# A change to a kernel

A Trainium2 kernel in raw Bass. Each change is traced through the code before it is run; then its result is given, and at the end why.

## The inputs

From the reference program:

~~~python
kernel_name = 'mk_xattn_ffn_d1_seqx_r4_e16d03'
~~~

The reference program's inputs, by name, type and shape:

~~~text
x: float32 [4, 512, 512]
ctx_2048: float32 [4, 512, 512]
L0_ffn_w_router: float32 [512, 128]
L0_ffn_w_gate: float32 [512, 2048]
L0_ffn_w_up: float32 [512, 2048]
L0_ffn_w_down: float32 [256, 512]
L0_ffn_amplitudes: float32 [128, 8, 2]
L0_ffn_expert_scale: float32 [128]
L0_ffn_shared_w_gate: float32 [512, 512]
L0_ffn_shared_w_up: float32 [512, 512]
L0_ffn_shared_w_down: float32 [512, 512]
~~~

## The kernel

This version passes the check below. Parts that the changes do not touch are left out, as marked.

~~~python
from contextlib import ExitStack
import concourse.bass as bass
from concourse import mybir
ALU = mybir.AluOpType
ACT = mybir.ActivationFunctionType
AX = mybir.AxisListType
F32 = mybir.dt.float32
F16 = mybir.dt.float16
BF16 = mybir.dt.bfloat16
U32 = mybir.dt.uint32
I32 = mybir.dt.int32
ABSMAX = bass.bass_isa.ReduceOp.absmax
# ... lines 13 to 24 left out
class Chain:
    def __init__(self, eng, sem, per_tile, t):
        self.eng, self.sem, self.per_tile, self.base, self.n = eng, sem, per_tile, per_tile * t, 0
# ... lines 28 to 30 left out
    def sync(self, back=0):
        self.eng.wait_ge(self.sem, self.base + (self.n - back))
    def end(self):
        assert self.n == self.per_tile, (self.n, self.per_tile)
def settle(eng, passed):
    eng.sem_inc(passed, 1)
def wait_at(eng, sem, value):
    if value > 0:
        eng.wait_ge(sem, value)
def build(nc, x, ctx, w_router, w_gate, w_up, w_down, amplitudes, expert_scale,
          s_gate, s_up, s_down, out):
    B, S, D = x.shape
    E = w_router.shape[1]
    I = w_down.shape[0]
    K = w_gate.shape[1] // I
    TOPK = 4
    KC = D // P
    NB = S // P
    TILES = B * NB
    CW = 512
    KPC = CW // I
    PAIRS = K // KPC
    IS = s_gate.shape[1]
    HW = I + IS
# ... lines 55 to 61 stand in the diff
        return max([m for m in range(1, n) if SLOT[m] == SLOT[n]], default=None)
    def slot_uses(n):
        return len([m for m in range(1, n + 1) if SLOT[m] == SLOT[n]])
    x_t = x.rearrange("b s d -> (b s) d")
    ctx_t = ctx.rearrange("b s d -> (b s) d")
    out_t = out.rearrange("b s d -> (b s) d")
    with ExitStack() as stack:
# ... lines 69 to 73 left out
        wgu = [sb(f"gate_up_{h}", [P, 2 * (PAIRS + 1), KC, CW], F16) for h in ("hi", "lo")]
# ... lines 75 to 77 left out
        w_back = sb("w_back", [P, CHUNKS])
# ... lines 79 to 139 left out
        before = sb("before", [P, E])
        picked = sb("picked", [P, E])
        weight = sb("weight", [P, E])
        weight_sum = sb("weight_sum", [P, 1])
        denom = sb("denom", [P, 1])
        inv_denom = sb("inv_denom", [P, 1])
        weightT = sb("weightT", [P, P])
        coef = sb("coef", [P, 2, K])
        silu = sb("silu", [P, 2, CW])
        part = sb("part", [P, 2, CW])
        hid = sb("hid", [P, 2, HW])
# ... lines 151 to 164 left out
        up_ps = [bank("up0"), bank("up1")]
        turn_ps = [bank("turn0"), bank("turn1")]
        even_ps, odd_ps = bank("even"), bank("odd")
        turned = [t[:].bitcast(F16) for t in turn_ps]
        SIDE = HW // 2
# ... lines 170 to 179 left out
        w_summed, w_lane, w_hi_done, w_ready = sem("w_summed"), sem("w_lane"), sem("w_hi_done"), sem("w_ready")
# ... lines 181 to 184 left out
        turned0, kept0, turned1, kept1 = sem("turned0"), sem("kept0"), sem("turned1"), sem("kept1")
# ... lines 186 to 194 left out
        coef_full, coef_done = sem("coef_full"), sem("coef_done")
        gate_full, up_full, silu_done = sem("gate_full"), sem("up_full"), sem("silu_done")
        up_read, mix_acc = sem("up_read"), sem("mix_acc")
        hid_step, h_hi_done = sem("hid_step"), sem("h_hi_done")
        out_scaled = sem("out_scaled")
        down_full, down_read = sem("down_full"), sem("down_read")
# ... lines 201 to 236 stand in the diff
            if n == 0:
                return wr[h][:].rearrange("p c w -> p (c w)")
            if n == DOWN:
                return wd[h][:].rearrange("p c w -> p (c w)")
            return wgu[h][:, n - 1].rearrange("p c w -> p (c w)")
# ... lines 242 to 252 stand in the diff
            else:
                eng.wait_ge(stage_in[SLOT[n]], 16 * slot_uses(n) + (16 if n == DOWN else 0))
        def wait_ctx_rounded(eng, c):
            if c in (2, 3):
                eng.wait_ge(ctx_round_dve, CTX_ROUNDS * (c - 1))
            else:
                eng.wait_ge(ctx_round_pool, CTX_ROUNDS * (c + 1 if c < 2 else c - 1))
        block = stack.enter_context(nc.Block())
        @block.sync
        def _(sp):
# ... lines 263 to 271 left out
            def load_chunk(n):
# ... lines 273 to 282 left out
                def put(dst0, src):
                    kc = src.shape[0] // P
# ... lines 285 to 324 left out
            sp.wait_ge(stored[0], 16 * (TILES // 2))
            sp.wait_ge(stored[1], 16 * (TILES // 2))
        @block.gpsimd
        def _(pool):
# ... lines 329 to 336 left out
            def scale_ctx(c):
                pool.wait_ge(ctx_lane, CTX_LANE * (c // NB + 1))
                k = c % NB
                c4 = lambda a: a.rearrange("p (c n) -> p c n", c=KC)
                nc.gpsimd.tensor_tensor(c4(ctx_in[:, k]), c4(ctx_in[:, k]),
                                        ctx_mul[:, k].unsqueeze(2).to_broadcast([P, KC, P]), ALU.mult
                                        ).then_inc(ctx_scaled_pool, 1)
            def round_ctx(c):
# ... lines 345 to 349 left out
                if c >= 2:
                    pool.wait_ge(turned0, turn_of(HI, "ctx", c - 2) + 1)
                ch.did(nc.gpsimd.tensor_tensor(ctx_q[:, k % 2], ctx_in[:, k], ctx_m[:, k % 2], ALU.subtract))
                ch.end()
            def rstd_of(t):
                pool.wait_ge(stat_step, STAT_STEPS * (t + 1))
                nc.gpsimd.tensor_tensor(rstd[:], var[:], minus_half[:], ALU.pow).then_inc(rstd_done, 1)
            def round_x(t):
# ... lines 358 to 361 left out
                if t >= 1:
                    pool.wait_ge(turned1, turn_of(LO, "x", t - 1) + 1)
                ch.did(nc.gpsimd.tensor_tensor(x_q[:], x_v[:], x_m[:], ALU.subtract))
                ch.end()
            def rstd2_of(t):
                ch = Chain(pool, rstd2_done, RSTD_STEPS, t)
                pool.wait_ge(ln_step, LN_STEPS * t + 4)
                ch.did(nc.gpsimd.tensor_tensor(gain2[:], var2[:], minus_half[:], ALU.pow))
                ch.sync()
                ch.did(nc.gpsimd.tensor_tensor(shift2[:], neg_mean2[:], gain2[:], ALU.mult))
# ... lines 372 to 380 stand in the diff
                    return
                pool.wait_ge(mix_acc, done)
                nc.gpsimd.tensor_tensor(mixed, mixed, one, ALU.add).then_inc(mix_acc, 1)
                pool.wait_ge(mix_acc, done + 1)
                nc.gpsimd.tensor_tensor(mixed, mixed, two, ALU.add).then_inc(mix_acc, 1)
            pool.wait_ge(made, 6)
            rstd_of(0)
            round_ctx(0)
            round_ctx(1)
            round_x(0)
# ... lines 391 to 420 stand in the diff
            def sum_w(n):
                wait_staged(act, n)
                nc.scalar.activation(w_part(0, n).bitcast(BF16), w_staged(n), ACT.Abs,
                                     accum_out=w_max[:, n:n + 1]).then_inc(w_summed, 1)
            def scale_ctx(k):
                act.wait_ge(ctx_lane, CTX_LANE)
                for kc in range(KC):
                    part_k = ctx_in[:, k, kc * P:(kc + 1) * P]
                    ins = nc.scalar.activation(part_k, part_k, ACT.Copy, scale=ctx_mul[:, k, kc:kc + 1])
                ins.then_inc(ctx_scaled_act, 1)
            def split_w(n):
                wait_scale(act, n)
                nc.scalar.activation(w_part(0, n), w_staged(n), ACT.Copy, scale=w_scale[:, n:n + 1]
                                     ).then_inc(w_hi_done, 1)
            def keep_ctx(c):
                b, k = c // NB, c % NB
                act.wait_ge(turned0, turn_of(HI, "ctx", c) + 1)
                if c == NB:
                    wait_ready(act, DOWN)
                nc.scalar.copy(ctx_qT[:, b, :, k * P:(k + 1) * P],
                               turned[0].bitcast(BF16)[:, 0:KC * P].rearrange("p (c n) -> p c n", c=KC)
                               ).then_inc(kept0, 1)
            def norm1(t):
                act.wait_ge(rstd_done, t + 1)
                wait_at(act, xq_step, XQ_STEPS * (t - 1) + 5)
                nc.scalar.activation(y[:], x_in[:, t % 2, :], ACT.Identity, bias=neg_mean[:]).then_inc(y_done, 1)
                act.wait_ge(y_done, 2 * t + 1)
                nc.scalar.activation(y[:], y[:], ACT.Copy, scale=rstd[:]).then_inc(y_done, 1)
            def keep_x(t):
                act.wait_ge(turned1, turn_of(LO, "x", t) + 1)
                wait_at(act, att_full, KC * t)
                nc.scalar.copy(x_qT[:].rearrange("p c n -> p (c n)"), turned[1].bitcast(BF16)[:, 0:KC * P]
                               ).then_inc(kept1, 1)
            def norm2(t):
# ... lines 455 to 458 left out
                if t >= 1:
                    act.wait_ge(turned0, turn_of(HI, "z", t - 1) + 1)
                nc.scalar.activation(z[0][:], x2[:, t % 3, :], ACT.Identity, bias=shift2[:], scale=gain2[:]
                                     ).then_inc(z_hi_done, 1)
            def keep_z(t):
                for h, full, kept in ((HI, turned0, kept0), (LO, turned1, kept1)):
                    act.wait_ge(full, turn_of(h, "z", t) + 1)
                    nc.scalar.copy(zT[h][:, t % 2].rearrange("p c n -> p (c n)"), turned[h][:, 0:KC * P]
                                   ).then_inc(kept, 1)
            def exps(t):
                nc.scalar.preload_act_table(ACT.Exp)
                act.wait_ge(top_step, TOP_STEPS * t + 4)
                nc.scalar.activation(prob[:], logit[:], ACT.Exp, bias=neg_max[:], accum_out=prob_sum[:]
                                     ).then_inc(exp_done, 1)
                nc.scalar.preload_act_table(ACT.Silu)
            def keep_weight(t):
                act.wait_ge(weight_turned, t + 1)
                wait_at(act, coef_full, t)
                nc.scalar.copy(weightT[:], turn_ps[0][:, side]).then_inc(weightT_kept, 1)
            def silus(t, p):
                k = use(t, p)
                act.wait_ge(gate_full, k + 1)
                wait_at(act, up_read, k - 1)
                n = chunk(p)
                nc.scalar.activation(silu[:, k % 2, :], gate_ps[k % 2][:], ACT.Silu, scale=w_back[:, n:n + 1]
                                     ).then_inc(silu_done, 1)
            def abs_shared(t):
                act.wait_ge(up_read, use(t, -1) + 1)
                nc.scalar.activation(hid_abs[:], hid[:, t % 2, I:HW], ACT.Abs,
                                     accum_out=shared_sum[:, t % 2:t % 2 + 1]).then_inc(shared_abs, 1)
            def h_hi(t):
                act.wait_ge(hid_step, HID_STEPS * t + 5)
                if t >= 1:
                    act.wait_ge(turned0, turn_of(HI, "h", t - 1) + 1)
                nc.scalar.activation(hs[0][:], hid[:, t % 2, :], ACT.Copy, scale=hid_scale[:]
                                     ).then_inc(h_hi_done, 1)
            def keep_h(t, h):
                full, kept = ((turned0, kept0), (turned1, kept1))[h]
                act.wait_ge(full, turn_of(h, "h", t) + 1)
                wait_at(act, down_full, t)
                nc.scalar.copy(hT[h][:].rearrange("p c n -> p (c n)"), turned[h][:, 0:HW]).then_inc(kept, 1)
            norm1(0)
            sum_w(0)
# ... lines 502 to 555 stand in the diff
                h_hi(t - 1)
                keep_h(t - 1, HI)
# ... lines 558 to 566 stand in the diff
                    norm1(t + 2)
# ... lines 568 to 577 stand in the diff
                if front:
                    keep_weight(t + 1)
            h_hi(TILES - 1)
            keep_h(TILES - 1, HI)
            keep_h(TILES - 1, LO)
        @block.tensor
        def _(pe):
            HI_LO = ((0, 0), (0, 1), (1, 0))
            def bank_free(bank, kind, i):
                at = USES[bank].index((kind, i))
# ... lines 588 to 590 left out
                if was == "weight":
                    pe.wait_ge(weightT_kept, n + 1)
                elif was == "coef":
                    pe.wait_ge(coef_done, n + 1)
# ... lines 595 to 598 left out
                elif was == "flip_w":
                    pe.wait_ge(w_lane, W_LANE * n + 1)
                elif was == "spread_w":
                    pe.wait_ge(w_lane, W_LANE * (n + 1))
                else:
                    pe.wait_ge((kept0, kept1)[bank], turn_of(bank, was, n) + 1)
            def flip_ctx(b):
                pe.wait_ge(ctx_maxed, NB * (b + 1))
                bank_free(LO, "flip_ctx", b)
                nc.tensor.transpose(turn_ps[1][0:NB * KC, side], ctx_max[:], ident32[:]).then_inc(lane_flipped, 1)
            def spread_ctx(b):
                pe.wait_ge(ctx_lane, CTX_LANE * b + 2)
                bank_free(LO, "spread_ctx", b)
                n = NB * KC
                nc.tensor.matmul(turn_ps[1][:, SIDE:SIDE + n], ones[0:n, :], lane_diag[0:n, 0:n], start=True, stop=True
                                 ).then_inc(lane_spread, 1)
            def flip_w(g):
                first, end = GROUPS[g]
                pe.wait_ge(w_summed, end)
                bank_free(LO, "flip_w", g)
                nc.tensor.transpose(turn_ps[1][0:end - first, side], w_max[:, first:end], ident32[:]
                                    ).then_inc(lane_flipped, 1)
            def spread_w(g):
                first, end = GROUPS[g]
                n = end - first
                pe.wait_ge(w_lane, W_LANE * g + 4)
                bank_free(LO, "spread_w", g)
                nc.tensor.matmul(turn_ps[1][:, SIDE:SIDE + n], ones[0:n, :], lane_diag[0:n, 0:n], start=True, stop=True
                                 ).then_inc(lane_spread, 1)
            def turn_ctx(c):
# ... lines 629 to 631 left out
                for kc in range(KC):
                    cols = slice(kc * P, (kc + 1) * P)
                    mm = nc.tensor.transpose(ps[:, cols], ctx_q[:, c % 2, cols], identb[:])
                mm.then_inc(turned0, 1)
            def turn_x(t):
                pe.wait_ge(x_round, X_ROUNDS * (t + 1))
                bank_free(LO, "x", t)
                ps = turned[1].bitcast(BF16)
                for kc in range(KC):
                    mm = nc.tensor.transpose(ps[:, kc * P:(kc + 1) * P], x_q[:, kc * P:(kc + 1) * P], identb[:])
                mm.then_inc(turned1, 1)
            def attend(t, kc):
                if kc == 0:
                    pe.wait_ge(kept1, turn_of(LO, "x", t) + 1)
                    pe.wait_ge(kept0, turn_of(HI, "ctx", t // NB * NB + NB - 1) + 1)
                    wait_at(pe, down_read, t - 2)
                elif kc == 1:
                    wait_at(pe, top_step, TOP_STEPS * (t - 1) + 1 if t else 0)
                else:
                    pe.wait_ge(att_step, ATT_STEPS * t + (kc - 1) * NB)
# ... lines 652 to 654 left out
            def turn_z(t, h):
# ... lines 656 to 661 left out
                for kc in range(KC):
                    mm = nc.tensor.transpose(turned[h][:, kc * P:(kc + 1) * P],
                                             z[h][:, kc * P:(kc + 1) * P], ident16[:])
                mm.then_inc((turned0, turned1)[h], 1)
            def route(t):
                pe.wait_ge(kept0, turn_of(HI, "z", t) + 1)
                pe.wait_ge(kept1, turn_of(LO, "z", t) + 1)
# ... lines 669 to 672 left out
                for kc in range(KC):
                    for a, w in HI_LO:
                        mm = nc.tensor.matmul(odd_ps[:, 0:E], zT[a][:, t % 2, kc, :], wr[w][:, kc, :],
                                              start=(n == 0), stop=(n == 3 * KC - 1))
                        n += 1
                mm.then_inc(logit_full, 1)
            def pair(t, p, between={}):
                k, n = use(t, p), chunk(p)
                for i, (ps, full) in enumerate(((gate_ps[k % 2], gate_full), (up_ps[k % 2], up_full))):
                    m = 0
                    for kc in range(KC):
                        if KC * i + kc in between:
                            between[KC * i + kc]()
                        if kc == 0:
# ... lines 687 to 689 left out
                        for a, w in HI_LO:
                            mm = nc.tensor.matmul(ps[:], zT[a][:, t % 2, kc, :], wgu[w][:, n - 1 + i, kc, :],
# ... lines 692 to 694 left out
            def turn_h(t, h):
                if h == HI:
                    pe.wait_ge(h_hi_done, t + 1)
                    bank_free(HI, "h", t)
                else:
                    pe.wait_ge(hid_step, HID_STEPS * (t + 1))
# ... lines 701 to 705 left out
            def turn_weight(t):
                pe.wait_ge(top_step, TOP_STEPS * (t + 1) - 2)
                bank_free(HI, "weight", t)
                nc.tensor.transpose(turn_ps[0][:, side], weight[:], ident32[:]).then_inc(weight_turned, 1)
            def coefs(t):
                pe.wait_ge(weightT_kept, t + 1)
                bank_free(HI, "coef", t)
                if t == 0:
                    pe.wait_ge(mix_step, MIX_STEPS)
                nc.tensor.matmul(turn_ps[0][:, SIDE:SIDE + K], weightT[:], mix[:], start=True, stop=True
                                 ).then_inc(coef_full, 1)
            def down(t):
                if t == 0:
                    wait_ready(pe, DOWN)
# ... lines 720 to 724 left out
                for a, w in HI_LO:
                    if w == 0:
                        pe.wait_ge((kept0, kept1)[a], turn_of(a, "h", t) + 1)
# ... lines 728 to 734 left out
            flip_ctx(0)
            spread_ctx(0)
            turn_ctx(0)
            turn_ctx(1)
            turn_x(0)
            turn_ctx(2)
            flip_w(0)
            turn_ctx(3)
# ... lines 743 to 802 stand in the diff
            down(TILES - 1)
        @block.vector
        def _(dve):
            def max_ctx(c):
                k = c % NB
                dve.wait_ge(ctx_loaded[k], 16 * (c // NB + 1))
                nc.vector.tensor_reduce(ctx_max[:, k * KC:(k + 1) * KC], ctx_in[:, k, :].rearrange("p (c n) -> p c n", c=KC),
                                        AX.X, ALU.max, apply_absolute_value=True).then_inc(ctx_maxed, 1)
            def lane_ctx(b):
                n = NB * KC
                ch = Chain(dve, ctx_lane, CTX_LANE, b)
                dve.wait_ge(lane_flipped, LANES.index(("ctx", b)) + 1)
                ch.did(nc.vector.tensor_reduce(lane_top[0:n], turn_ps[1][0:n, side], AX.X, ALU.max))
# ... lines 816 to 818 left out
            def scales_ctx(ch, b):
                n = NB * KC
                rows = ctx_scale[:, b * NB:(b + 1) * NB, :].rearrange("p t c -> p (t c)")
                dve.wait_ge(lane_spread, LANES.index(("ctx", b)) + 1)
# ... lines 823 to 826 left out
            def scale_ctx(c):
# ... lines 828 to 838 left out
            def mask_ctx(c):
# ... lines 840 to 851 left out
            def round_ctx(c):
# ... lines 853 to 857 left out
                dve.wait_ge(turned0, turn_of(HI, "ctx", c - 2) + 1)
                ch.did(nc.vector.tensor_tensor(ctx_q[:, k % 2], ctx_in[:, k], ctx_m[:, k % 2], ALU.subtract))
                ch.end()
            def stats(t):
# ... lines 862 to 871 left out
            def quantise_x(t):
# ... lines 873 to 891 left out
            def attention(t, *kcs):
                dve.wait_ge(xq_step, XQ_STEPS * t + 4)
                for kc in kcs:
                    ch = Chain(dve, att_step, ATT_STEPS, t)
                    ch.n = kc * NB
                    dve.wait_ge(att_full, KC * t + (kc + 1))
                    ps = (even_ps, odd_ps)[kc % 2]
                    for nb in range(NB):
                        cols = slice(nb * P, (nb + 1) * P)
# ... lines 901 to 906 left out
            def stats2(t):
# ... lines 908 to 917 left out
            def z_lo(ch, t):
                dve.wait_ge(y2_done, t + 1)
                dve.wait_ge(z_hi_done, t + 1)
                if t >= 1:
                    dve.wait_ge(turned1, turn_of(LO, "z", t - 1) + 1)
                ch.did(nc.vector.tensor_tensor(z[1][:], y2[:], z[0][:], ALU.subtract))
                ch.end()
            def largest(t):
# ... lines 926 to 943 left out
            def pick(ch, t):
                ch.sync()
                dve.wait_ge(exp_done, t + 1)
                ch.did(nc.vector.scalar_tensor_tensor(weight[:], picked[:], 1.0, prob[:],
                                                      ALU.mult, ALU.mult, accum_out=weight_sum[:]))
                ch.sync()
                ch.did(nc.vector.scalar_tensor_tensor(denom[:], prob_sum[:], TOP_EPS, weight_sum[:],
                                                      ALU.mult, ALU.add))
                ch.sync()
                ch.did(nc.vector.reciprocal(inv_denom[:], denom[:]))
                ch.end()
# ... lines 955 to 971 stand in the diff
            def combine(t, p):
                k, n = use(t, p), chunk(p) + 1
                dve.wait_ge(up_full, k + 1)
                dve.wait_ge(silu_done, k + 1)
                if p < 0:
                    nc.vector.scalar_tensor_tensor(hid[:, t % 2, I:HW], up_ps[k % 2][:], w_back[:, n:n + 1],
# ... lines 978 to 989 stand in the diff
            def scale_h(t):
# ... lines 991 to 997 stand in the diff
                ch.did(nc.vector.tensor_scalar(hid_tmp[:], hid_max[:], shared_top[:], TO_2_14,
                                               ALU.max, ALU.mult))
                ch.sync()
# ... lines 1001 to 1005 left out
            def split_h(ch, t):
                dve.wait_ge(h_hi_done, t + 1)
                ch.sync()
                if t >= 1:
                    dve.wait_ge(turned1, turn_of(LO, "h", t - 1) + 1)
# ... lines 1011 to 1013 left out
            def finish(t):
# ... lines 1015 to 1019 left out
                nc.vector.scalar_tensor_tensor(y_out[:, t % 2, :], even_ps[:], out_scale[:], x2[:, t % 3, :],
                                               ALU.mult, ALU.add).then_inc(down_read, 1)
            def lane_w(g):
# ... lines 1023 to 1025 left out
                dve.wait_ge(lane_flipped, LANES.index(("w", g)) + 1)
# ... lines 1027 to 1033 left out
                ch.did(nc.vector.tensor_scalar(lane_diag[0:n, 0:n], ident32[0:n, 0:n], lane_unit[0:n], None, ALU.mult))
                return ch
            def scales_w(ch, g):
                first, end = GROUPS[g]
                one, ps = slice(first, end), turn_ps[1][:, SIDE:SIDE + end - first]
                dve.wait_ge(lane_spread, LANES.index(("w", g)) + 1)
                ch.did(nc.vector.reciprocal(w_scale[:, one], ps))
                ch.did(nc.vector.tensor_scalar(w_back[:, one], ps, 1.0 if first == DOWN else 1.0 / LN_GAIN, None, ALU.mult))
                ch.end()
# ... lines 1043 to 1049 stand in the diff
            def mixes():
                ch = Chain(dve, mix_step, MIX_STEPS, 0)
                dve.wait_ge(small_in, 32)
                ch.did(nc.vector.tensor_tensor(amp_sq[:], amp[:], amp[:], ALU.mult))
# ... lines 1054 to 1072 left out
            max_ctx(2)
            max_ctx(3)
            scales_ctx(lane_ctx(0), 0)
            scale_ctx(0)
            mask_ctx(0)
            scale_ctx(1)
            mask_ctx(1)
            quantise_x(0)
            mask_ctx(2)
            round_ctx(2)
            mask_ctx(3)
            round_ctx(3)
            scale_of_w(0)
# ... lines 1086 to 1138 stand in the diff
                split_h(hid_chain, s)
# ... lines 1140 to 1145 stand in the diff
                if ahead:
                    stats(t + 2)
                combine(t, 0)
# ... lines 1149 to 1170 stand in the diff
            split_h(scale_h(TILES - 1), TILES - 1)
            finish(TILES - 1)
_INS = ["x", "ctx_2048", "L0_ffn_w_router", "L0_ffn_w_gate", "L0_ffn_w_up", "L0_ffn_w_down",
        "L0_ffn_amplitudes", "L0_ffn_expert_scale", "L0_ffn_shared_w_gate", "L0_ffn_shared_w_up",
# ... lines 1175 to 1191 left out
~~~

## The check

Each version is built for the chip and then run in the instruction-level simulator with its race detector on. The run must end, and the outputs must be finite and agree with the reference within bounds. A version can fail by a data race, a semaphore race, a deadlock, NaN or inf, wrong values, a read of memory that it has not written, or a refusal by the build. The simulator fills memory that was never written with NaN and refuses most reads of bytes that still belong to an earlier tile.

## Change 1, to the kernel above

~~~diff
--- before.py
+++ after.py
@@ -55,7 +55,7 @@
     HC = HW // P
     CHUNKS = 2 + 2 * (PAIRS + 1)
     DOWN = CHUNKS - 1
-    GROUPS = [(0, 1)] + [(n, min(n + 2, CHUNKS)) for n in range(1, CHUNKS, 2)]
+    GROUPS = [(0, 3)] + [(n, min(n + 2, CHUNKS)) for n in range(3, CHUNKS, 2)]
     assert IS == CW and D == CW and E == P and NB == 4 and KPC == 2 and KC == 4
     SLOT = {1: 0, 2: 1, 3: 2, 4: 3, 5: 4, 6: 0, 7: 1, 8: 2, 9: 4, 10: 0, DOWN: 3}
     def slot_before(n):
@@ -201,36 +201,57 @@
         stored = [sem(f"stored{i}") for i in range(2)]
         CTX_LANE, CTX_MASKS, CTX_ROUNDS = 4, 2, 2
         STAT_STEPS, RSTD_STEPS, XQ_STEPS, X_ROUNDS, ATT_STEPS, LN_STEPS = 4, 2, 7, 2, 16, 5
-        TOP_STEPS, HID_STEPS, W_LANE, MIX_STEPS, MIX_ACC = 10, 6, 6, 6, 2 * PAIRS - 1
+        TOP_STEPS, HID_STEPS, W_LANE, MIX_STEPS = 10, 6, 6, 6
         HI, LO = 0, 1
         def lanes():
             out = [("ctx", 0)] + [("w", g) for g in range(len(GROUPS))]
             return out + [("ctx", b) for b in range(1, B)]
         LANES = lanes()
+        def ctx_turns(t):
+            j, b = t % NB, t // NB
+            c = (b + 1) * NB
+            if b + 1 >= B:
+                return [], []
+            if j == 1 and b > 0:
+                return [], [c, c + 1]
+            if j == 2:
+                return ([], [c + 2, c + 3]) if b > 0 else ([c, c + 1], [c + 2, c + 3])
+            return [], []
+        def ctx_lanes_in(t):
+            return t % NB == 0 and t > 0 and t // NB + 1 < B
         def uses0():
-            out = [("ctx", c) for c in range(NB)] + [("z", 0), ("weight", 0), ("coef", 0), ("z", 1), ("weight", 1)]
-            for t in range(1, TILES):
-                j, b, front = t % NB, t // NB, t + 1 < TILES
-                ctxs = [("ctx", (b + 1) * NB + k) for k in range(NB)] if j == 2 and b + 1 < B else []
-                out += [("coef", t), ("h", t - 1)] + ctxs[:2] + [("z", t + 1)] * front + ctxs[2:]
-                out += [("weight", t + 1)] * front
+            out = [("ctx", c) for c in range(NB)] + [("z", 0), ("weight", 0), ("coef", 0), ("z", 1), ("weight", 1), ("coef", 1)]
+            out += [("z", 2), ("weight", 2)]
+            for t in range(2, TILES):
+                front = t + 1 < TILES
+                early, late = ctx_turns(t)
+                out += [("coef", t)] + [("h", 0)] * (t == 2) + [("h", t - 1)] + [("ctx", c) for c in early]
+                out += [("z", t + 1)] * front + [("ctx", c) for c in late] + [("weight", t + 1)] * front
             return out + [("h", TILES - 1)]
         def uses1():
             def lane(what, i):
                 return [("flip_" + what, i), ("spread_" + what, i)]
-            out = lane("ctx", 0) + [("x", 0)] + lane("w", 0) + lane("w", 1) + lane("w", 2) + [("z", 0), ("x", 1)]
-            out += lane("w", 3) + lane("w", 4) + [("z", 1)] + lane("w", 5) + lane("w", 6)
-            for t in range(1, TILES):
-                j, b, front = t % NB, t // NB, t + 1 < TILES
-                ctxs = lane("ctx", b + 1) if j == 1 and b + 1 < B else []
-                out += [("x", t + 1)] * front + [("h", t - 1)] + ctxs[:1] + [("z", t + 1)] * front + ctxs[1:]
+            out = lane("ctx", 0) + [("x", 0)] + lane("w", 0) + [("z", 0), ("x", 1)] + lane("w", 1) + [("z", 1)]
+            out += lane("w", 2) + lane("w", 3) + [("x", 2)] + lane("w", 4) + lane("w", 5) + lane("ctx", 1) + [("z", 2)]
+            for t in range(2, TILES):
+                front = t + 1 < TILES
+                out += [("h", 0)] * (t == 2) + [("x", t + 1)] * front + [("h", t - 1)] + [("z", t + 1)] * front
+                if ctx_lanes_in(t):
+                    out += lane("ctx", t // NB + 1)
             return out + [("h", TILES - 1)]
         USES = [uses0(), uses1()]
         TURNS = [[use for use in uses if use[0] in ("ctx", "x", "z", "h")] for uses in USES]
         def turn_of(bank, kind, i):
             return TURNS[bank].index((kind, i))
+        PAIR_ORDER = [(t, p) for p in range(-1, PAIRS) for t in range(2)]
+        PAIR_ORDER += [(t, p) for t in range(2, TILES) for p in range(-1, PAIRS)]
+        MIX_ORDER = [(t, p) for t, p in PAIR_ORDER if p >= 0]
         def use(t, p):
-            return (PAIRS + 1) * t + (1 + p)
+            return PAIR_ORDER.index((t, p))
+        def mixed_at(t, p):
+            return MIX_ORDER.index((t, p))
+        def mix_count(n):
+            return sum(1 if p == 0 else 2 for t, p in MIX_ORDER[:n + 1])
         def chunk(p):
             return 1 + 2 * (p + 1)
         def w_part(h, n):
@@ -242,11 +263,13 @@
         def w_staged(n):
             width = KC * E if n == 0 else HC * D if n == DOWN else KC * CW
             return y_out[:, 1, :] if n == 0 else stage[SLOT[n]][:, 0:width]
+        SPLITS = [1, 2, 0] + list(range(3, CHUNKS))
+        LOWS = [1, 0, 2] + list(range(3, CHUNKS))
         def wait_scale(eng, n):
             group = [first <= n < end for first, end in GROUPS].index(True)
             eng.wait_ge(w_lane, W_LANE * (group + 1))
         def wait_ready(eng, n):
-            eng.wait_ge(w_ready, n + 1)
+            eng.wait_ge(w_ready, LOWS.index(n) + 1)
         def wait_staged(eng, n):
             if n == 0:
                 eng.wait_ge(router_in, 16)
@@ -372,9 +395,9 @@
                 ch.end()
             def mix_parts(t, p):
                 pool.wait_ge(up_read, use(t, p) + 1)
-                mixed = hid[:, t % 2, 0:I]
-                one, two = part[:, p % 2, 0:I], part[:, p % 2, I:CW]
-                done = MIX_ACC * t + max(2 * p - 1, 0)
+                mixed, n = hid[:, t % 2, 0:I], mixed_at(t, p)
+                one, two = part[:, n % 2, 0:I], part[:, n % 2, I:CW]
+                done = mix_count(n - 1)
                 if p == 0:
                     wait_at(pool, hid_step, HID_STEPS * (t - 1))
                     nc.gpsimd.tensor_tensor(mixed, one, two, ALU.add).then_inc(mix_acc, 1)
@@ -391,30 +414,52 @@
             rstd_of(1)
             rstd2_of(0)
             round_x(1)
-            for t in range(TILES):
-                j, b = t % NB, t // NB
-                front, ahead, more = t + 1 < TILES, t + 2 < TILES, b + 1 < B
-                ctxs = [(b + 1) * NB + k for k in range(NB)]
-                if t >= 1:
-                    mix_parts(t - 1, 3)
-                if j == 2 and more:
-                    round_ctx(ctxs[0])
-                    round_ctx(ctxs[1])
+            rstd2_of(1)
+            mix_parts(0, 0)
+            rstd_of(2)
+            mix_parts(1, 0)
+            round_x(2)
+            mix_parts(0, 1)
+            mix_parts(1, 1)
+            rstd2_of(2)
+            mix_parts(0, 2)
+            rstd_of(3)
+            mix_parts(1, 2)
+            round_x(3)
+            mix_parts(0, 3)
+            for c in range(NB, 2 * NB):
+                scale_ctx(c)
+            for t in range(2, TILES):
+                b = t // NB
+                front, ahead = t + 1 < TILES, t + 2 < TILES
+                early, late = ctx_turns(t)
+                mix_parts(t - 1, 3)
+                for c in early:
+                    round_ctx(c)
+                if t % NB == 1 and b + 1 < B:
+                    for c in range((b + 1) * NB, (b + 2) * NB):
+                        scale_ctx(c)
+                if t % NB == 2 and b > 0:
+                    for c in late[:1]:
+                        round_ctx(c)
                 if front:
                     rstd2_of(t + 1)
                 mix_parts(t, 0)
                 if ahead:
                     rstd_of(t + 2)
-                if j == 1 and more:
-                    for c in ctxs:
-                        scale_ctx(c)
-                if j == 2 and more:
-                    round_ctx(ctxs[2])
-                    round_ctx(ctxs[3])
+                if t % NB == 2 and b > 0:
+                    for c in late[1:]:
+                        round_ctx(c)
                 mix_parts(t, 1)
                 if ahead:
                     round_x(t + 2)
+                if t % NB == 1 or b == 0:
+                    for c in late[:1]:
+                        round_ctx(c)
                 mix_parts(t, 2)
+                if t % NB == 1 or b == 0:
+                    for c in late[1:]:
+                        round_ctx(c)
             mix_parts(TILES - 1, 3)
         @block.scalar
         def _(act):
@@ -502,54 +547,68 @@
             scale_ctx(2)
             scale_ctx(3)
             sum_w(1)
-            for c in range(2):
-                keep_ctx(c)
+            keep_ctx(0)
+            sum_w(2)
+            keep_ctx(1)
             keep_x(0)
-            for c in range(2, NB):
-                keep_ctx(c)
+            keep_ctx(2)
+            keep_ctx(3)
+            split_w(1)
+            norm1(1)
+            split_w(2)
             split_w(0)
-            sum_w(2)
-            split_w(1)
-            split_w(2)
-            norm1(1)
+            norm2(0)
             sum_w(3)
+            keep_z(0)
             sum_w(4)
-            norm2(0)
-            keep_z(0)
+            keep_x(1)
             split_w(3)
+            silus(0, -1)
             split_w(4)
             exps(0)
+            norm2(1)
+            abs_shared(0)
+            keep_z(1)
             sum_w(5)
-            silus(0, -1)
-            abs_shared(0)
+            keep_weight(0)
             sum_w(6)
-            keep_weight(0)
-            keep_x(1)
+            silus(1, -1)
             split_w(5)
+            exps(1)
+            abs_shared(1)
+            split_w(6)
+            norm1(2)
             silus(0, 0)
-            split_w(6)
             sum_w(7)
+            keep_weight(1)
             sum_w(8)
-            norm2(1)
+            silus(1, 0)
             split_w(7)
+            split_w(8)
+            keep_x(2)
             silus(0, 1)
-            split_w(8)
             sum_w(9)
-            keep_z(1)
             sum_w(10)
-            norm1(2)
+            silus(1, 1)
             split_w(9)
+            split_w(10)
             silus(0, 2)
-            split_w(10)
-            exps(1)
+            norm2(2)
             sum_w(DOWN)
+            norm1(3)
+            silus(1, 2)
+            split_w(DOWN)
             silus(0, 3)
-            split_w(DOWN)
-            keep_weight(1)
-            for t in range(1, TILES):
-                j, b = t % NB, t // NB
-                front, ahead, more = t + 1 < TILES, t + 2 < TILES, b + 1 < B
-                ctxs = [(b + 1) * NB + k for k in range(NB)]
+            keep_z(2)
+            exps(2)
+            silus(1, 3)
+            h_hi(0)
+            keep_weight(2)
+            keep_h(0, HI)
+            keep_h(0, LO)
+            for t in range(2, TILES):
+                front, ahead = t + 1 < TILES, t + 2 < TILES
+                early, late = ctx_turns(t)
                 if front:
                     keep_x(t + 1)
                 silus(t, -1)
@@ -558,9 +617,8 @@
                 silus(t, 0)
                 keep_h(t - 1, LO)
                 abs_shared(t)
-                if j == 2 and more:
-                    keep_ctx(ctxs[0])
-                    keep_ctx(ctxs[1])
+                for c in early:
+                    keep_ctx(c)
                 if front:
                     norm2(t + 1)
                 if ahead:
@@ -568,10 +626,16 @@
                 silus(t, 1)
                 if front:
                     keep_z(t + 1)
+                if t % NB == 2 and t > NB:
+                    for c in late[:1]:
+                        keep_ctx(c)
                 silus(t, 2)
-                if j == 2 and more:
-                    keep_ctx(ctxs[2])
-                    keep_ctx(ctxs[3])
+                if t % NB == 2 and t > NB:
+                    for c in late[1:]:
+                        keep_ctx(c)
+                else:
+                    for c in late:
+                        keep_ctx(c)
                 if front:
                     exps(t + 1)
                 silus(t, 3)
@@ -743,60 +807,57 @@
             spread_w(0)
             for kc in range(KC):
                 attend(0, kc)
-            flip_w(1)
-            spread_w(1)
-            flip_w(2)
-            spread_w(2)
             turn_z(0, HI)
             turn_z(0, LO)
-            route(0)
-            pair(0, -1)
+            pair(0, -1, {2: lambda: route(0), 4: lambda: turn_x(1), 6: lambda: flip_w(1)})
+            for kc in range(KC):
+                attend(1, kc)
+            spread_w(1)
             turn_weight(0)
             coefs(0)
-            turn_x(1)
-            flip_w(3)
-            spread_w(3)
-            pair(0, 0, {4: lambda: attend(1, 0), 5: lambda: attend(1, 1), 6: lambda: attend(1, 2)})
-            attend(1, 3)
-            flip_w(4)
-            spread_w(4)
-            pair(0, 1)
             turn_z(1, HI)
             turn_z(1, LO)
-            flip_w(5)
-            spread_w(5)
-            route(1)
-            pair(0, 2)
-            flip_w(6)
-            spread_w(6)
-            turn_weight(1)
-            pair(0, 3)
-            for t in range(1, TILES):
-                j, b, s, u = t % NB, t // NB, t - 1, t + 1
-                front, more = u < TILES, b + 1 < B
-                ctxs = [(b + 1) * NB + k for k in range(NB)]
-                early = {0: lambda: coefs(t), 2: lambda: turn_x(u), 6: lambda: attend(u, 0), 7: lambda: attend(u, 1)}
-                pair(t, -1, early if front else {0: lambda: coefs(t)})
+            pair(1, -1, {2: lambda: route(1), 6: lambda: flip_w(2)})
+            pair(0, 0, {1: lambda: spread_w(2), 2: lambda: turn_weight(1), 4: lambda: coefs(1)})
+            pair(1, 0, {6: lambda: flip_w(3)})
+            pair(0, 1, {1: lambda: spread_w(3), 5: lambda: turn_x(2), 6: lambda: attend(2, 0), 7: lambda: attend(2, 1)})
+            pair(1, 1, {1: lambda: attend(2, 2), 3: lambda: attend(2, 3), 6: lambda: flip_w(4)})
+            pair(0, 2, {1: lambda: spread_w(4)})
+            pair(1, 2, {6: lambda: flip_w(5)})
+            pair(0, 3, {1: lambda: spread_w(5), 5: lambda: flip_ctx(1)})
+            pair(1, 3, {1: lambda: spread_ctx(1), 2: lambda: turn_z(2, HI), 3: lambda: turn_z(2, LO), 5: lambda: route(2)})
+            turn_weight(2)
+            for t in range(2, TILES):
+                s, u = t - 1, t + 1
+                front, lanes_now = u < TILES, ctx_lanes_in(t)
+                early, late = ctx_turns(t)
+                if t == 2:
+                    pair(t, -1, {0: lambda: coefs(t), 1: lambda: turn_h(0, HI), 2: lambda: turn_h(0, LO), 4: lambda: down(0),
+                                 5: lambda: turn_x(u), 6: lambda: attend(u, 0), 7: lambda: attend(u, 1)})
+                elif front:
+                    pair(t, -1, {0: lambda: coefs(t), 2: lambda: turn_x(u), 6: lambda: attend(u, 0), 7: lambda: attend(u, 1)})
+                else:
+                    pair(t, -1, {0: lambda: coefs(t)})
                 pair(t, 0, {1: lambda: turn_h(s, HI), 2: lambda: attend(u, 2), 3: lambda: turn_h(s, LO),
                             6: lambda: attend(u, 3)} if front else
                            {1: lambda: turn_h(s, HI), 3: lambda: turn_h(s, LO)})
                 down(s)
-                if j == 1 and more:
-                    pair(t, 1, {6: lambda: flip_ctx(b + 1)})
-                elif j == 2 and more:
-                    pair(t, 1, {1: lambda: turn_ctx(ctxs[0]), 5: lambda: turn_ctx(ctxs[1])})
+                if early:
+                    pair(t, 1, {1: lambda: turn_ctx(early[0]), 5: lambda: turn_ctx(early[1])})
                 else:
                     pair(t, 1)
-                if front:
-                    pair(t, 2, {1: lambda: turn_z(u, HI), 2: lambda: turn_z(u, LO), 6: lambda: route(u)})
-                else:
-                    pair(t, 2)
                 third = {6: lambda: turn_weight(u)} if front else {}
-                if j == 1 and more:
-                    third[0] = lambda: spread_ctx(b + 1)
-                if j == 2 and more:
-                    third[1] = lambda: turn_ctx(ctxs[2])
-                    third[4] = lambda: turn_ctx(ctxs[3])
+                second = {1: lambda: turn_z(u, HI), 2: lambda: turn_z(u, LO), 6: lambda: route(u)} if front else {}
+                if late and t % NB == 2 and t > NB:
+                    second[4] = lambda: turn_ctx(late[0])
+                    third[1] = lambda: turn_ctx(late[1])
+                elif late:
+                    third[1] = lambda: turn_ctx(late[0])
+                    third[3] = lambda: turn_ctx(late[1])
+                if lanes_now:
+                    third[1] = lambda: flip_ctx(t // NB + 1)
+                    third[5] = lambda: spread_ctx(t // NB + 1)
+                pair(t, 2, second)
                 pair(t, 3, third)
             turn_h(TILES - 1, HI)
             turn_h(TILES - 1, LO)
@@ -955,17 +1016,17 @@
             def coefficients(t):
                 dve.wait_ge(coef_full, t + 1)
                 dve.wait_ge(top_step, TOP_STEPS * (t + 1))
-                if t == 0:
-                    nc.vector.tensor_scalar(coef[:, 0], turn_ps[0][:, SIDE:SIDE + K], inv_denom[:], None, ALU.mult
+                if t < 2:
+                    nc.vector.tensor_scalar(coef[:, t], turn_ps[0][:, SIDE:SIDE + K], inv_denom[:], None, ALU.mult
                                             ).then_inc(coef_done, 1)
                     return
                 nc.vector.scalar_tensor_tensor(coef[:, t % 2], turn_ps[0][:, SIDE:SIDE + K], inv_denom[:], up_back[:],
                                                ALU.mult, ALU.mult).then_inc(coef_done, 1)
             def unscale_coef(p):
                 two = slice(KPC * p, KPC * (p + 1))
-                dve.wait_ge(coef_done, 1)
+                dve.wait_ge(coef_done, 2)
                 wait_scale(dve, chunk(p) + 1)
-                nc.vector.tensor_scalar(coef[:, 0, two], coef[:, 0, two], w_back[:, chunk(p) + 1:chunk(p) + 2], None, ALU.mult
+                nc.vector.tensor_scalar(coef[:, :, two], coef[:, :, two], w_back[:, chunk(p) + 1:chunk(p) + 2], None, ALU.mult
                                         ).then_inc(up_back_done, 1)
                 nc.vector.tensor_copy(up_back[:, two], w_back[:, chunk(p) + 1:chunk(p) + 2].to_broadcast([P, KPC])
                                       ).then_inc(up_back_done, 1)
@@ -978,12 +1039,13 @@
                                                    silu[:, k % 2, :], ALU.mult, ALU.mult).then_inc(up_read, 1)
                     return
                 dve.wait_ge(coef_done, t + 1)
-                if t == 0:
+                if t < 2:
                     dve.wait_ge(up_back_done, 2 * p + 1)
-                wait_at(dve, mix_acc, MIX_ACC * t + max(2 * (p - 2), 0) + 1 if p >= 2 else MIX_ACC * (t - 1) + (2 * (p + 2)))
+                m = mixed_at(t, p)
+                wait_at(dve, mix_acc, mix_count(m - 2))
                 for i in range(KPC):
                     cols = slice(i * I, (i + 1) * I)
-                    ins = nc.vector.scalar_tensor_tensor(part[:, p % 2, cols], up_ps[k % 2][:, cols],
+                    ins = nc.vector.scalar_tensor_tensor(part[:, m % 2, cols], up_ps[k % 2][:, cols],
                                                          coef[:, t % 2, KPC * p + i:KPC * p + i + 1], silu[:, k % 2, cols],
                                                          ALU.mult, ALU.mult)
                 ins.then_inc(up_read, 1)
@@ -991,7 +1053,7 @@
                 ch = Chain(dve, hid_step, HID_STEPS, t)
                 dve.wait_ge(shared_abs, t + 1)
                 ch.did(nc.vector.tensor_scalar(shared_top[:], shared_sum[:, t % 2:t % 2 + 1], SMALLEST, None, ALU.max))
-                dve.wait_ge(mix_acc, MIX_ACC * (t + 1))
+                dve.wait_ge(mix_acc, mix_count(mixed_at(t, PAIRS - 1)))
                 ch.did(nc.vector.tensor_reduce(hid_max[:], hid[:, t % 2, 0:I], AX.X, ALU.max,
                                                apply_absolute_value=True))
                 ch.sync()
@@ -1043,7 +1105,7 @@
             def scale_of_w(g):
                 scales_w(lane_w(g), g)
             def lo_w(n):
-                dve.wait_ge(w_hi_done, n + 1)
+                dve.wait_ge(w_hi_done, SPLITS.index(n) + 1)
                 wait_scale(dve, n)
                 nc.vector.scalar_tensor_tensor(w_part(1, n), w_staged(n), w_scale[:, n:n + 1], w_part(0, n),
                                                ALU.mult, ALU.subtract).then_inc(w_ready, 1)
@@ -1086,53 +1148,72 @@
             stats(1)
             attention(0, 0, 1, 2, 3)
             ln = stats2(0)
+            lo_w(1)
             lo_w(0)
+            z_lo(ln, 0)
+            quantise_x(1)
+            lo_w(2)
+            mixes()
+            top_chain = largest(0)
+            attention(1, 0, 1, 2, 3)
+            ln = stats2(1)
             scale_of_w(1)
-            mixes()
-            lo_w(1)
-            z_lo(ln, 0)
-            lo_w(2)
-            scale_of_w(2)
-            quantise_x(1)
-            pick(largest(0), 0)
+            pick(top_chain, 0)
             combine(0, -1)
             lo_w(3)
+            z_lo(ln, 1)
             coefficients(0)
             lo_w(4)
+            pick(largest(1), 1)
+            scale_of_w(2)
+            combine(1, -1)
+            coefficients(1)
             unscale_coef(0)
-            scale_of_w(3)
-            attention(1, 0, 1, 2, 3)
-            ln = stats2(1)
             lo_w(5)
             combine(0, 0)
-            z_lo(ln, 1)
+            stats(2)
             lo_w(6)
-            scale_of_w(4)
+            scale_of_w(3)
+            combine(1, 0)
             unscale_coef(1)
             lo_w(7)
+            quantise_x(2)
             combine(0, 1)
             lo_w(8)
-            stats(2)
+            attention(2, 0, 1)
+            combine(1, 1)
+            unscale_coef(2)
+            attention(2, 2, 3)
+            ln = stats2(2)
+            scale_of_w(4)
+            lo_w(9)
+            combine(0, 2)
+            z_lo(ln, 2)
+            stats(3)
+            lo_w(10)
+            combine(1, 2)
+            unscale_coef(3)
             scale_of_w(5)
-            unscale_coef(2)
-            top_chain = largest(1)
-            lo_w(9)
-            quantise_x(2)
-            lo_w(10)
-            combine(0, 2)
-            scale_of_w(6)
-            unscale_coef(3)
-            pick(top_chain, 1)
+            for c in range(NB, 2 * NB):
+                max_ctx(c)
+            combine(0, 3)
             lo_w(DOWN)
-            for t in range(1, TILES):
+            quantise_x(3)
+            scales_ctx(lane_ctx(1), 1)
+            hid_chain = scale_h(0)
+            top_chain = largest(2)
+            split_h(hid_chain, 0)
+            pick(top_chain, 2)
+            for t in range(2, TILES):
                 j, b, s, u = t % NB, t // NB, t - 1, t + 1
-                front, ahead, more = u < TILES, t + 2 < TILES, b + 1 < B
-                ctxs = [(b + 1) * NB + k for k in range(NB)]
+                front, ahead, lanes_now = u < TILES, t + 2 < TILES, ctx_lanes_in(t)
+                early, late = ctx_turns(t)
                 combine(s, 3)
-                if j == 2 and more:
-                    mask_ctx(ctxs[0])
-                    mask_ctx(ctxs[1])
+                for c in early:
+                    mask_ctx(c)
                 coefficients(t)
+                if t == 2:
+                    finish(0)
                 hid_chain = scale_h(s)
                 if front:
                     attention(u, 0)
@@ -1140,6 +1221,9 @@
                 if front:
                     attention(u, 1)
                 combine(t, -1)
+                if j == 2 and b > 0:
+                    for c in late:
+                        mask_ctx(c)
                 if front:
                     attention(u, 2, 3)
                     ln = stats2(u)
@@ -1149,22 +1233,22 @@
                 finish(s)
                 if front:
                     z_lo(ln, u)
-                if j == 1 and more:
-                    for c in ctxs:
-                        max_ctx(c)
                 if ahead:
                     quantise_x(t + 2)
-                if j == 1 and more:
-                    ctx_chain = lane_ctx(b + 1)
+                if lanes_now:
+                    for k in range(NB):
+                        max_ctx((b + 1) * NB + k)
                 combine(t, 1)
-                if j == 2 and more:
-                    mask_ctx(ctxs[2])
-                    mask_ctx(ctxs[3])
+                if j == 1 or b == 0:
+                    for c in late:
+                        mask_ctx(c)
                 if front:
                     top_chain = largest(u)
-                if j == 1 and more:
+                if lanes_now:
+                    ctx_chain = lane_ctx(b + 1)
+                combine(t, 2)
+                if lanes_now:
                     scales_ctx(ctx_chain, b + 1)
-                combine(t, 2)
                 if front:
                     pick(top_chain, u)
             combine(TILES - 1, 3)
~~~

### Trace

1. The diff, hunk by hunk.
 - GROUPS: first weight group becomes chunks 0 to 2. Touches `w_max`, `w_scale`, `w_back`, bank `turn1`, `w_lane`.
 - Helpers: MIX_ACC removed. `ctx_turns`, `ctx_lanes_in`, `uses0`, `uses1`, PAIR_ORDER, MIX_ORDER, `use`, `mixed_at`, `mix_count` set the turn order of `turn0`/`turn1` and the numbers waited for on `up_read`, `mix_acc`, `gate_full`, `up_full`, `silu_done`.
 - SPLITS and LOWS: `w_hi_done` and `w_ready` numbers.
 - GpSimd: `mix_parts` indexes `part` by mix number; new prologue; loop from t=2.
 - ScalarE: new prologue; loop from t=2; ctx keeps moved.
 - TensorE: tiles 0 and 1 interleaved pair by pair; loop from t=2.
 - VectorE: `coefficients` and `unscale_coef` work on both `coef` slots; `combine` and `scale_h` use `mix_count`; `lo_w` uses SPLITS; new prologue and loop.

2. GROUPS. DOWN = CHUNKS - 1, and SLOT covers 1 to 10 plus DOWN, so CHUNKS = 12 and PAIRS = 4. Groups are (0,3),(3,5),(5,7),(7,9),(9,11),(11,12), six in all. `spread_w` takes n = 3 columns at SIDE, which is small. `scales_w` compares `first == DOWN`, true only for group 5. ScalarE runs `sum_w(0)`, `sum_w(1)`, `keep_ctx(0)`, `sum_w(2)`, and `flip_w(0)` waits `w_summed` at 3. Could `keep_ctx(0)` hold that up? It needs only `turn_ctx(0)`, which TensorE issues before `flip_w(0)`. No cycle.

3. Bank order. TensorE on `turn0`: ctx 0 to 3, z0, weight0, coef0, z1, weight1 (pair(0,0) key 2), coef1 (key 4), z2, weight2, coef2, h0, h1, ctx 4, 5, z3, ctx 6, 7, weight3. `uses0` lists the same. On `turn1`: ctx lane 0, x0, w0, z0, x1, w1, z1, w2, w3, x2, w4, w5, ctx lane 1, z2, h0, x3, h1, z3. `uses1` agrees. For t=6 with three batches, `second[4]` and `third[1]` put the two late turns after z7 and before weight7, as listed. This closes.

4. SPLITS and LOWS. ScalarE issues `split_w` as 1, 2, 0, 3 and so on; SPLITS is [1, 2, 0, 3...]. VectorE issues `lo_w` as 1, 0, 2, 3; LOWS is [1, 0, 2, 3...]. So `lo_w(1)` waits `w_hi_done` ≥ 1, `lo_w(0)` ≥ 3, `lo_w(2)` ≥ 2. `norm1(1)` stands between `split_w(1)` and `split_w(2)`; it waits `rstd_done` ≥ 2, which follows `stats(1)`, placed before `lo_w(0)` on VectorE. No cycle. The slot waits in `load_chunk` are left out.

5. Pair order. PAIR_ORDER begins (0,-1),(1,-1),(0,0),(1,0),(0,1),(1,1). `pair`, `silus` and `combine` run in that order, and VectorE finishes with `combine(0, 3)`, then `combine(s, 3)` at t=2 with s=1. Thus use(0,-1)=0, use(1,-1)=1, use(0,0)=2, use(1,3)=9, use(2,-1)=10. The counts agree with issue order.

6. `mix_acc` in `mix_parts`. MIX_ORDER is (0,0),(1,0),(0,1),(1,1) and so on. `done = mix_count(n - 1)`. For (0,0), n=0, and `mix_count(-1)` sums `MIX_ORDER[:0]`, giving 0; with p=0 `done` is not used in the shown branch anyway. For (0,1), n=2: mix_count(1) sums two firsts, giving 2, which is the number after (0,0) and (1,0). This closes.

7. `mix_acc` in `combine`. The line is `wait_at(dve, mix_acc, mix_count(m - 2))`, its purpose being that `part[:, m % 2]` is free again.
 - A middle trip: m=2 gives mix_count(0) = 1, the add of (0,0), which frees slot 0. m=3 gives mix_count(1) = 2. m=4 gives mix_count(2) = 4.
 - The first trips: m=1 gives mix_count(-1), `MIX_ORDER[:0]`, sum 0, so `wait_at` issues nothing. m=0 gives mix_count(-2), `MIX_ORDER[:n + 1]` with n = -2, which is `MIX_ORDER[:-1]`.
 Question: is that slice empty? A negative Python stop counts from the end, so it is every entry except the last. One tile contributes 1 + 2 + 2 + 2 = 7 and the last entry (TILES-1, 3) contributes 2, so the value is 7·TILES - 2. With four batches, TILES is 16 and the value is 110. It is above 0, so `wait_at` does issue `wait_ge(mix_acc, 110)`.

8. Does anything keep `combine(0, 0)` away from that wait? The `p < 0` branch returns earlier only for p = -1. `dve.wait_ge(coef_done, 1)` and `dve.wait_ge(up_back_done, 1)` are met by `coefficients(0)` and `unscale_coef(0)`. m = mixed_at(0, 0) = 0, so the wait stands on the VectorE queue ahead of the products that increment `up_read`.

9. Who could raise `mix_acc` to 7·TILES - 2? Only `mix_parts` is shown incrementing it. Its first call is `mix_parts(0, 0)`, opened by `pool.wait_ge(up_read, use(t, p) + 1)`, which is 3. `up_read` stands at 2 after `combine(0, -1)` and `combine(1, -1)`; the third increment is the `ins.then_inc(up_read, 1)` of `combine(0, 0)` itself. GpSimd waits for VectorE, VectorE for GpSimd. Even without that cycle, the awaited value needs the mixes of the last tile, whose combines lie later on the same VectorE queue. The hang is certain on every schedule. The Trainium skill page on debugging hangs names an unsatisfiable set of semaphore waits as a usual cause, and this is one.

10. Does VectorE get that far, or does something stop earlier? `coefficients(1)` needs `coefs(1)`, at pair(0,0) key 4 on TensorE. pair(0,0) has k=2 and reuses `gate_ps[0]` and `up_ps[0]`, released by `silus(0, -1)` and `combine(0, -1)`, both done by then. `coefs(1)` needs `keep_weight(1)`, which ScalarE issues after `silus(0, 0)`.
 - `silus(0, 0)` waits `gate_full` ≥ 3. The gate half of pair(0,0) is keys 0 to 3, before key 4, so it does not wait for `coefs(1)`.
 - `turn_weight(1)` at key 2 needs `pick(largest(1), 1)`, which VectorE issues before `coefficients(1)`.
 - `sum_w(7)` before `keep_weight(1)` needs chunk 7 in slot 1, used by chunk 2, released by `lo_w(2)`, already issued.
 No earlier cycle appears; if one existed the outcome would have the same class.

11. Operands before that point. `unscale_coef(0)` uses `coef[:, :, two]`, shape [P, 2, 2], with a [P, 1] scalar; partitions come from dim 0, and it is legal on VectorE. Both slots were written by `coefficients(0)` and `coefficients(1)`, and `coef_done` is waited for at 2. `combine` indexes `coef` by t % 2, matching `coef[:, t]` for t < 2. No unwritten read shows.

12. Remaining places. `scale_h(0)` waits mix_count(mixed_at(0, 3)): index 6, sum 1+1+2+2+2+2+2 = 12, correct for the mix order. The h0 turns, `down(0)` and `finish(0)` at t=2 come in a consistent order. None is reached.

13. Weighing. The turn order, split order and pair numbers agree with issue order. The one certain fault is `mix_count(m - 2)` at m = 0, where the slice wraps round and turns "no wait" into a wait for nearly all mixes. VectorE stalls at `combine(0, 0)`, GpSimd at `mix_parts(0, 0)`, and the other engines drain behind them. No race or unwritten read found lies before it. The forecast is a deadlock.

Verdict before the run: it deadlocks (chance of passing: 2 in 100).

### Result

The version read memory that it had not written, or went out of bounds.

~~~text
RuntimeError: Attempt to read data for sbuf tensor zT_hi (id: 68) accessed memory that's uninitialized
~~~

## Trying a fix

The message names `zT_hi`, filled by `keep_z`. Only `route(t)` waits on `kept0`/`kept1` for z. `pair(0, -1, {2: lambda: route(0), ...})` moved that wait behind the products of keys 0 and 1, and `pair(1, -1, ...)` likewise. The repair puts both waits before the first product; inside `pair` they leave `route` in place.

Four waits behind it cannot be met. Steps 7 to 9 found `mix_count(-2)`. `keep_z(1)` precedes `keep_weight(0)`, but `coefs(0)` precedes `turn_z(1, HI)`. `split_w(5)` needs `scale_of_w(2)`, behind `pick(largest(1), 1)`, which needs the later `exps(1)`. `norm1(2)` needs `rstd_of(2)`, behind `mix_parts(0, 0)` and thus `combine(0, 0)`, which needs the later `silus(0, 0)` and `keep_weight(1)`. The count is clamped and three ScalarE calls move.

~~~diff
--- before.py
+++ after.py
@@ -252,5 +252,5 @@
             return MIX_ORDER.index((t, p))
         def mix_count(n):
-            return sum(1 if p == 0 else 2 for t, p in MIX_ORDER[:n + 1])
+            return sum(1 if p == 0 else 2 for t, p in MIX_ORDER[:max(n + 1, 0)])
         def chunk(p):
             return 1 + 2 * (p + 1)
@@ -569,14 +569,13 @@
             norm2(1)
             abs_shared(0)
+            keep_weight(0)
             keep_z(1)
             sum_w(5)
-            keep_weight(0)
             sum_w(6)
             silus(1, -1)
+            exps(1)
             split_w(5)
-            exps(1)
             abs_shared(1)
             split_w(6)
-            norm1(2)
             silus(0, 0)
             sum_w(7)
@@ -584,4 +583,5 @@
             sum_w(8)
             silus(1, 0)
+            norm1(2)
             split_w(7)
             split_w(8)
@@ -742,4 +742,7 @@
                 mm.then_inc(logit_full, 1)
             def pair(t, p, between={}):
+                if p < 0:
+                    pe.wait_ge(kept0, turn_of(HI, "z", t) + 1)
+                    pe.wait_ge(kept1, turn_of(LO, "z", t) + 1)
                 k, n = use(t, p), chunk(p)
                 for i, (ps, full) in enumerate(((gate_ps[k % 2], gate_full), (up_ps[k % 2], up_full))):
~~~

Every product of `pair` now follows both copies into its `zT` slot, and later tiles have met these waits in `route`. Walking the four compute queues through the new prologue and tile 2 finds no further cycle: `norm1(2)` still precedes `keep_x(2)`, and `exps(1)` needs only `largest(1)`. The risk lies in left-out lines, above all where the sync queue places the loads of x and ctx among the weight chunks, since `stats(2)` now comes before `lo_w(6)`. A pass is somewhat likelier than not. Chance of passing: 66 in 100.

The patched version passed the check.

The pass confirms the patch as a whole; the chip did not run it, and no hunk ran alone. It cures the unwritten read, tile 1 included, and keeps the interleaving. It gives up the products issued ahead of `kept0`/`kept1` and three ScalarE placements. The try's "Only `route(t)` waits" is false: `bank_free` also waits for them, through `turn_of(bank, was, n) + 1`, at the bank's next use. The sync queue's order stayed unread.

## Why change 1 failed

A read of what another engine writes needs, ahead of it on its own queue, a wait that can be met only after that write is done. Before the change `route(0)` stood ahead of `pair(0, -1)`, and its waits held back everything that TensorE issued after them. By the Trainium skill's architecture page, engines synchronise only through semaphores, so a chip could use stale bytes here (not run).

The faults behind it break a second rule: a wait needs an increment reachable without passing the wait itself.

The trace in hindsight. No step visited the operands of `pair(0, -1)`. Step 5 counted pairs, and step 11 closed with "No unwritten read shows" after looking only at `coef`. That closing sentence is false: the reads of `zT` in keys 0 and 1 of `pair(0, -1)` come before that point. Asking who waits for `keep_z` before `matmul(ps[:], zT[a]...` would have shown the gap.

Step 10's "No earlier cycle appears" is false: the three ScalarE orders that the try names close cycles. Step 13 is therefore false too, since the slice is not "The one certain fault". With the read set aside, VectorE would stop at `coefficients(0)`, before `combine(0, 0)`. The forecast of a deadlock named the wrong class, because the unwritten read comes first.

Step 7's wrapped slice is a true fault, with 7·TILES - 2 counted correctly, but it lies later on the path. The patched version removes it with `max(n + 1, 0)`. These deadlocks follow from the code; no run shows them.

To carry over. When a call that carries semaphore waits is moved into the middle of another routine on the same queue, check every read now issued ahead of it that relied on those waits.
